# A change to a kernel

A Trainium2 kernel in Tile for eight cores. Each change is traced through the code before it is run; then its result is given, and at the end why.

## The inputs

From the reference program:

~~~python
kernel_name = 'mk_conv_seq_d2_conv_nchw512_3c52a3'
~~~

The reference program's inputs, by name, type and shape, before any split over the cores:

~~~text
x: bfloat16 [8, 512, 32, 32]
L0_conv_gn_scale: bfloat16 [512]
L0_conv_gn_bias: bfloat16 [512]
L0_conv_qkv_w: bfloat16 [1536, 512]
L0_conv_qkv_b: bfloat16 [1536]
L0_conv_proj_w: bfloat16 [512, 512]
L0_conv_proj_b: bfloat16 [512]
L1_conv_Wq: bfloat16 [64, 512]
L1_conv_bq: bfloat16 [64]
L1_conv_Wk: bfloat16 [64, 512]
L1_conv_bk: bfloat16 [64]
L1_conv_Wv: bfloat16 [512, 512]
L1_conv_bv: bfloat16 [512]
L1_conv_gamma: bfloat16 [1]
~~~

## The kernel

This version passes the check below.

~~~python
import concourse.bass as bass
import concourse.tile as tile
from concourse import mybir
from concourse.libnrt import (
    PhysicalAddress,
    get_dma_mask_from_physical,
    logical_to_physical_core_id,
)
from concourse.masks import make_identity
F32 = mybir.dt.float32
BF16 = mybir.dt.bfloat16
I32 = mybir.dt.int32
ALU = mybir.AluOpType
ACTF = mybir.ActivationFunctionType
AX = mybir.AxisListType
ENG = mybir.EngineType
C = 512
N = 1024
CT = 4
HEADS = 8
PAIRS = 4
MT = 8
SCALE = 0.125
NWARM = 12
EV_ACT = (0, 2, 3, 5, 7)
RS_LO = 2.0 ** -60
RS_HI = 2.0 ** 40
def input_shard_spec():
    return {"x": (("core_a", "core_b", "hbm"), None, None, None)}
def kernel(tc, ins, outs):
    nc = tc.nc
    x_d = ins["x"].rearrange("b c h w -> (b c) (h w)")
    out_d = outs[0].rearrange("b c h w -> b c (h w)")
    qkv_w = ins["L0_conv_qkv_w"]
    proj_w = ins["L0_conv_proj_w"]
    PSUM = bass.MemoryType.PSUM
    import contextlib
    es = contextlib.ExitStack()
    with es:
        const = es.enter_context(tc.sbuf_pool(name="const", bufs=1))
        keep = es.enter_context(tc.sbuf_pool(name="keep", bufs=1))
        small = es.enter_context(tc.sbuf_pool(name="small", bufs=4))
        ps0 = contextlib.ExitStack()
        pools = [ps0.enter_context(tc.psum_pool(name="scp", bufs=3)), ps0.enter_context(tc.psum_pool(name="mmp", bufs=2))]
        def sc_tile(dtype=F32, shape=(128, 2, 512)):
            return pools[0].tile(list(shape), dtype, name="sc", tag="sc")
        def mm_tile(shape=(128, 512), dtype=F32):
            return pools[1].tile(list(shape), dtype, name="mm", tag="mm")
        x_sb = keep.tile([128, CT, N], BF16, name="x_sb")
        for t in range(CT):
            eng, u = [(nc.sync, 0), (nc.scalar, 3), (nc.sync, 1), (nc.scalar, 2)][t]
            eng.dma_start(out=x_sb[:, u, :], in_=x_d[u * 128:(u + 1) * 128, :])
        ident = const.tile([128, 128], BF16, name="ident")
        make_identity(nc, ident[:])
        def rows(ap, n):
            return ap.rearrange("(r k) -> r k", r=n)
        vec = const.tile([128, 128], BF16, name="vec")
        nc.vector.memset(vec[:], 0.0)
        vec2 = const.tile([128, 128], BF16, name="vec2")
        nc.vector.memset(vec2[:], 0.0)
        wrm = const.tile([128, 512], BF16, name="wrm")
        nc.vector.memset(wrm[:], 0.0)
        for r0, n, nm in [(0, 4, "L0_conv_gn_scale"), (4, 4, "L0_conv_gn_bias"), (8, 12, "L0_conv_qkv_b")]:
            nc.gpsimd.dma_start(out=vec[r0:r0 + n, :], in_=rows(ins[nm], n))
        gmask = const.tile([128, 128], F32, name="gmask")
        nc.gpsimd.memset(gmask[:], 1.0 / 16.0)
        gview = gmask[:].rearrange("p (b k) -> p b k", b=8)
        nc.gpsimd.affine_select(
            out=gview, in_=gview, pattern=[[-16, 8], [0, 16]], compare_op=ALU.is_ge,
            fill=0.0, base=0, channel_multiplier=1,
        )
        nc.gpsimd.affine_select(
            out=gview, in_=gview, pattern=[[16, 8], [0, 16]], compare_op=ALU.is_ge,
            fill=0.0, base=15, channel_multiplier=-1,
        )
        ones = const.tile([128, 1], F32, name="ones")
        nc.vector.memset(ones[:], 1.0)
        gam = const.tile([128, 1], BF16, name="gam")
        for r0, n, nm in [(0, 4, "L0_conv_proj_b"), (4, 4, "L1_conv_bv")]:
            nc.gpsimd.dma_start(out=vec2[r0:r0 + n, :], in_=rows(ins[nm], n))
        for i, nm in enumerate(["L1_conv_bq", "L1_conv_bk"]):
            nc.gpsimd.dma_start(out=vec2[8:9, i * 64:(i + 1) * 64], in_=rows(ins[nm], 1))
        nc.gpsimd.dma_start(
            out=gam[:], in_=ins["L1_conv_gamma"].rearrange("(a b) -> a b", a=1).broadcast_to([128, 1])
        )
        early = contextlib.ExitStack()
        ep = early.enter_context(tc.sbuf_pool(name="early", bufs=1))
        epe = early.enter_context(tc.sbuf_pool(name="epe", bufs=2))
        wn = ep.tile([128, 12, C], BF16, name="wn")
        qkv_r = qkv_w.rearrange("(t p) c -> p t c", p=128)
        for lo, hi in [(4, 5), (0, 1), (8, 10)]:
            nc.sync.dma_start(out=wn[:, lo:hi, :], in_=qkv_r[:, lo:hi, :])
        wT = ep.tile([128, CT, 12 * 128], BF16, name="wT")
        wpT = keep.tile([128, CT, C], BF16, name="wpT")
        wvT = keep.tile([128, CT, C], BF16, name="wvT")
        wqkT = keep.tile([128, CT, 128], BF16, name="wqkT")
        for lo, hi in ((5, 8), (1, 4), (10, 12)):
            for ct in range(CT):
                nc.sync.dma_start_transpose(
                    wT[:, ct, lo * 128:hi * 128], qkv_w[lo * 128:hi * 128, ct * 128:(ct + 1) * 128]
                )
        for ct in range(CT):
            cs = slice(ct * 128, (ct + 1) * 128)
            nc.sync.dma_start_transpose(wqkT[:, ct, 0:64], ins["L1_conv_Wq"][:, cs])
            nc.sync.dma_start_transpose(wqkT[:, ct, 64:128], ins["L1_conv_Wk"][:, cs])
            nc.sync.dma_start_transpose(wpT[:, ct, :], proj_w[:, cs])
            nc.sync.dma_start_transpose(wvT[:, ct, :], ins["L1_conv_Wv"][:, cs])
        def transpose_w(dst, src, ot, eng, pool_tile):
            ps = pool_tile((128, 4, 128), BF16)
            for ct in range(CT):
                nc.tensor.transpose(ps[:, ct, :], src[:, ot, ct * 128:(ct + 1) * 128], ident[:])
            d = dst[:, :, ot * 128:(ot + 1) * 128]
            if eng == "act":
                nc.scalar.copy(out=d, in_=ps)
            else:
                nc.vector.tensor_copy(out=d, in_=ps)
        def tr_early(shape, dtype):
            return pools[0].tile([128, 4, 128], BF16, name="trw", tag="sc")
        def tr_mm(shape, dtype):
            return pools[1].tile([128, 4, 128], BF16, name="trm", tag="mm")
        nc.scalar.preload_act_table_set("natural_log_exp_and_others")
        vf = const.tile([128, 32], F32, name="vf")
        vf2 = const.tile([128, 16], F32, name="vf2")
        gns, gnb = vf[:, 0:4], vf[:, 4:8]
        qkb = vf[:, 8:16]
        pb, bv1 = vf2[:, 0:4], vf2[:, 4:8]
        bqk1 = vf2[:, 8:9]
        stat = ep.tile([128, CT, 2], F32, name="stat")
        gvar = ep.tile([128, CT], F32, name="gvar")
        gmean = ep.tile([128, CT], F32, name="gmean")
        rstd = ep.tile([128, CT], F32, name="rstd")
        ga = ep.tile([128, CT], F32, name="ga")
        gb = ep.tile([128, CT], F32, name="gb")
        h_sb = ep.tile([128, CT, N], BF16, name="h_sb")
        scr = ep.tile([128, 2, N], BF16, name="scr")
        bvb = const.tile([128, CT], BF16, name="bvb")
        gamf = const.tile([128, 1], F32, name="gamf")
        gbv = const.tile([128, CT], F32, name="gbv")
        bst = ep.tile([128, 3, 2, 6], F32, name="bst")
        def stats_dve(t, hs=(0, 1)):
            for h in hs:
                nc.vector.bn_stats(out=bst[:, t, h, :], in_=x_sb[:, t, h * 512:(h + 1) * 512])
        def stats_fin():
            for t in range(3):
                nc.vector.bn_aggr(out=stat[:, t, :], in_=bst[:, t, 0:(2 if t < 2 else 1), :])
            nc.vector.tensor_mul(out=gvar[:, 0:3], in0=stat[:, 0:3, 0], in1=stat[:, 0:3, 0])
            nc.vector.tensor_add(out=stat[:, 0:3, 1], in0=stat[:, 0:3, 1], in1=gvar[:, 0:3])
            nc.vector.scalar_tensor_tensor(
                out=stat[:, 2, :], in0=stat[:, 2, :], scalar=half[:], in1=sth[:], op0=ALU.mult, op1=ALU.add
            )
        def stats_act(t, dst, lo, hi):
            w = hi - lo
            nc.scalar.activation(
                out=scr[:, 0, 0:w], in_=x_sb[:, t, lo:hi], func=ACTF.Square, scale=1.0 / 32.0, accum_out=dst[:, 1:2]
            )
            nc.scalar.activation(
                out=scr[:, 1, 0:w], in_=x_sb[:, t, lo:hi], func=ACTF.Copy, scale=1.0 / N, accum_out=dst[:, 0:1]
            )
        sth = ep.tile([128, 2], F32, name="sth")
        half = ep.tile([128, 1], F32, name="half")
        nc.vector.memset(half[:], 0.5)
        with tc.manual_schedule(engines={ENG.PE, ENG.DVE, ENG.Activation}):
            wps = mm_tile()
            def warm(n):
                for _ in range(n):
                    nc.tensor.matmul(wps, lhsT=wrm[:, 0:128], rhs=wrm[:], start=True, stop=True)
            warm(NWARM)
            stats_dve(0)
            stats_dve(1)
            stats_act(3, stat[:, 3, :], 0, N)
            stats_dve(2, (0,))
            stats_act(2, sth, 512, N)
            stats_fin()
            transpose_w(wT, wn, 4, "act", tr_early)
            transpose_w(wT, wn, 0, "act", tr_early)
            warm(3)
            vps = tr_early(None, None)
            nc.tensor.transpose(vps[:, 0, :], vec[:], ident[:])
            nc.vector.tensor_copy(out=vf[:], in_=vps[:, 0, 0:32])
            gps = mm_tile((128, 8))
            nc.tensor.matmul(
                gps, lhsT=gmask[:], rhs=stat[:].rearrange("p a b -> p (a b)"), start=True, stop=True
            )
            gst = gps.rearrange("p (a b) -> p a b", b=2)
            nc.vector.tensor_copy(out=gmean[:], in_=gst[:, :, 0])
            nc.vector.tensor_mul(out=gvar[:], in0=gmean[:], in1=gmean[:])
            nc.vector.tensor_sub(out=gvar[:], in0=gst[:, :, 1], in1=gvar[:])
            nc.vector.tensor_scalar(
                out=gvar[:], in0=gvar[:], scalar1=0.0, scalar2=1e-5, op0=ALU.max, op1=ALU.add
            )
            nc.scalar.activation(out=rstd[:], in_=gvar[:], func=ACTF.Ln)
            nc.scalar.activation(out=rstd[:], in_=rstd[:], func=ACTF.Exp, scale=-0.5)
            for ot in (8, 9):
                transpose_w(wT, wn, ot, "act", tr_early)
                warm(2)
            warm(4)
            nc.vector.tensor_mul(out=ga[:], in0=rstd[:], in1=gns)
            nc.vector.tensor_mul(out=gb[:], in0=gmean[:], in1=ga[:])
            nc.vector.tensor_sub(out=gb[:], in0=gnb, in1=gb[:])
            for lo in (0, 512):
                for t in range(CT):
                    if t == 3:
                        nc.scalar.activation(
                            out=h_sb[:, t, lo:lo + 512], in_=x_sb[:, t, lo:lo + 512], func=ACTF.Identity,
                            scale=ga[:, t:t + 1], bias=gb[:, t:t + 1],
                        )
                    else:
                        nc.vector.tensor_scalar(
                            out=h_sb[:, t, lo:lo + 512], in0=x_sb[:, t, lo:lo + 512], scalar1=ga[:, t:t + 1],
                            scalar2=gb[:, t:t + 1], op0=ALU.mult, op1=ALU.add,
                        )
        def vec2_job():
            ps = tr_mm(None, None)
            nc.tensor.transpose(ps[:, 0, :], vec2[:], ident[:])
            nc.vector.tensor_copy(out=vf2[:], in_=ps[:, 0, 0:16])
            nc.vector.tensor_copy(out=bvb[:], in_=vf[:, 16:20])
            nc.vector.tensor_copy(out=gamf[:], in_=gam[:])
            nc.vector.tensor_scalar(out=gbv[:], in0=bv1, scalar1=gamf[:], scalar2=None, op0=ALU.mult)
        q_sb = ep.tile([128, PAIRS, N], BF16, name="q_sb")
        k_sb = ep.tile([128, PAIRS, N], BF16, name="k_sb")
        v_sb = ep.tile([128, MT, HEADS, 65], BF16, name="v_sb")
        nc.gpsimd.memset(v_sb[:, :, :, 64:65], 1.0)
        o_sb = ep.tile([128, 8, C], BF16, name="o_sb")
        x1p = ep.tile([128, CT, 512], F32, name="x1p")
        oT = ep.tile([128, PAIRS, N], BF16, name="oT")
        sums = ep.tile([128, 8, HEADS], F32, name="sums")
        pbe = const.tile([128, CT], F32, name="pbe")
        x1 = keep.tile([128, CT, N], BF16, name="x1")
        q1 = [keep.tile([128, 512], BF16, name=f"q1{i}") for i in range(2)]
        k1 = keep.tile([128, 512], BF16, name="k1")
        def qk1_mm(nh, qkps):
            s = slice(nh * 512, (nh + 1) * 512)
            for ct in range(CT):
                nc.tensor.matmul(
                    qkps[nh], lhsT=wqkT[:, ct, :], rhs=x1[:, ct, s], start=ct == 0, stop=ct == CT - 1
                )
        def k1_ev(nh, qkps):
            nc.scalar.activation(
                out=k1[nh * 64:nh * 64 + 64, :], in_=qkps[nh][64:128, :], func=ACTF.Identity,
                bias=bqk1[64:128, :], scale=1.0,
            )
        def q1_ev(lo, hi, eng, qkps):
            src = qkps[lo // 512][0:64, lo % 512:lo % 512 + hi - lo]
            if eng == "act":
                nc.scalar.activation(
                    out=q1[lo // 512][0:64, lo % 512:lo % 512 + hi - lo], in_=src, func=ACTF.Identity, bias=bqk1[0:64, :], scale=1.0
                )
            else:
                nc.vector.tensor_scalar(
                    out=q1[lo // 512][0:64, lo % 512:lo % 512 + hi - lo], in0=src, scalar1=bqk1[0:64, :], scalar2=None, op0=ALU.add
                )
        def q1_dup(lo, hi):
            t, a, b = q1[lo // 512], lo % 512, lo % 512 + hi - lo
            nc.vector.tensor_copy(out=t[64:128, a:b], in_=t[0:64, a:b])
        def qk_job(ot, lo, hi, act=False):
            dst = q_sb[:, ot, :] if ot < 4 else k_sb[:, ot - 4, :]
            ps = mm_tile((128, hi - lo))
            for ct in range(CT):
                nc.tensor.matmul(
                    ps, lhsT=wT[:, ct, ot * 128:(ot + 1) * 128],
                    rhs=h_sb[:, ct, lo:hi], start=ct == 0, stop=ct == CT - 1,
                )
                if ct == 1:
                    yield
            if act:
                nc.scalar.activation(
                    out=dst[:, lo:hi], in_=ps, func=ACTF.Identity, bias=qkb[:, ot:ot + 1], scale=1.0
                )
            else:
                nc.vector.tensor_scalar(
                    out=dst[:, lo:hi], in0=ps, scalar1=qkb[:, ot:ot + 1], scalar2=None, op0=ALU.add
                )
        def run(g):
            for _ in g:
                pass
        def v_job(mt, half):
            ps = mm_tile((128, 256))
            o0 = 1024 + half * 256
            for ct in range(CT):
                nc.tensor.matmul(
                    ps, lhsT=h_sb[:, ct, mt * 128:(mt + 1) * 128],
                    rhs=wT[:, ct, o0:o0 + 256], start=ct == 0, stop=ct == CT - 1,
                )
            nc.vector.tensor_copy(
                out=v_sb[:, mt, half * 4:half * 4 + 4, 0:64],
                in_=ps.rearrange("p (h d) -> p h d", h=4),
            )
        E_t = {}
        def av_job(p, n2, alloc=mm_tile):
            Ep = E_t[p]
            ps = alloc(shape=(128, 2, 2, 65))
            for a in range(2):
                nt = n2 * 2 + a
                for hd in range(2):
                    for mt in range(MT):
                        nc.tensor.matmul(
                            ps[:, a, hd, :], lhsT=Ep[:, mt, hd, nt * 128:(nt + 1) * 128],
                            rhs=v_sb[:, mt, 2 * p + hd, :], start=mt == 0, stop=mt == MT - 1,
                        )
                if a == 0:
                    yield
            rs = sums[:, 2 * n2:2 * n2 + 2, 2 * p:2 * p + 2]
            nc.vector.reciprocal(out=rs, in_=ps[:, :, :, 64])
            nc.vector.tensor_tensor(
                out=o_sb[:, 2 * n2:2 * n2 + 2, p * 128:(p + 1) * 128].rearrange("p a (h d) -> p a h d", h=2),
                in0=ps[:, :, :, 0:64], in1=rs.unsqueeze(3).broadcast_to([128, 2, 2, 64]), op=ALU.mult,
            )
        def tr_job(p, half, alloc=mm_tile):
            ps = alloc(shape=(128, 512), dtype=BF16)
            for a in range(4):
                nc.tensor.transpose(
                    ps[:, a * 128:(a + 1) * 128], o_sb[:, half * 4 + a, p * 128:(p + 1) * 128], ident[:]
                )
            nc.vector.tensor_copy(out=oT[:, p, half * 512:(half + 1) * 512], in_=ps)
        def proj_job(ot, nh, alloc=mm_tile):
            ps = alloc(shape=(128, 512))
            for ct in range(CT):
                nc.tensor.matmul(
                    ps, lhsT=wpT[:, ct, ot * 128:(ot + 1) * 128],
                    rhs=oT[:, ct, nh * 512:(nh + 1) * 512], start=ct == 0, stop=ct == CT - 1,
                )
            s = slice(nh * 512, (nh + 1) * 512)
            nc.vector.scalar_tensor_tensor(
                out=x1[:, ot, s], in0=ps, scalar=pbe[:, ot:ot + 1], in1=x_sb[:, ot, s],
                op0=ALU.add, op1=ALU.add,
            )
        def pbe_job():
            ps = mm_tile((128, CT))
            for ot in range(CT):
                for ct in range(CT):
                    nc.tensor.matmul(
                        ps[:, ot:ot + 1], lhsT=wpT[:, ct, ot * 128:(ot + 1) * 128],
                        rhs=bvb[:, ct:ct + 1], start=ct == 0, stop=ct == CT - 1,
                    )
            nc.vector.tensor_add(out=pbe[:], in0=ps, in1=pb)
        with tc.manual_schedule(engines={ENG.PE}):
            run(qk_job(4, 0, 256))
            run(qk_job(0, 0, 512, True))
            run(qk_job(4, 256, 512))
            def one(f, *args):
                f(*args)
                yield
            def qk_jobs(p):
                return [
                    (0.53, 2, qk_job(o + p, lo, lo + 512)) for lo in (0, 512) for o in (0, 4)
                ]
            def v_jobs(half):
                return [(0.53, 1, one(v_job, mt, half)) for mt in range(MT)]
            def tr_dma(p, nts):
                for nt in nts:
                    nc.sync.dma_start_transpose(
                        oT[:, p, nt * 128:(nt + 1) * 128], o_sb[:, nt, p * 128:(p + 1) * 128]
                    )
            def av_tr(p, n2):
                yield from av_job(p, n2)
                tr_dma(p, (2 * n2, 2 * n2 + 1))
                yield
            def av_tr_jobs(p):
                return [(0.53, 2, av_tr(p, n2)) for n2 in range(4)]
            def pproj_job(ot):
                ps = mm_tile()
                for ct in range(CT - 1):
                    nc.tensor.matmul(
                        ps, lhsT=wpT[:, ct, ot * 128:(ot + 1) * 128], rhs=oT[:, ct, 0:512],
                        start=ct == 0, stop=ct == CT - 2,
                    )
                nc.vector.scalar_tensor_tensor(
                    out=x1p[:, ot, :], in0=ps, scalar=pbe[:, ot:ot + 1], in1=x_sb[:, ot, 0:512],
                    op0=ALU.add, op1=ALU.add,
                )
            def mix(a, b):
                r, ia, ib = [], 0, 0
                while ia < len(a) or ib < len(b):
                    if ib >= len(b) or (ia < len(a) and ia * len(b) <= ib * len(a)):
                        r.append(a[ia])
                        ia += 1
                    else:
                        r.append(b[ib])
                        ib += 1
                return r
            phases = [
                [(0.53, 2, qk_job(4, 512, 1024)), (0.53, 2, qk_job(0, 512, 1024))]
                + mix(v_jobs(0), qk_jobs(1) + [(0.2, 1, one(vec2_job))]),
                mix(av_tr_jobs(0), qk_jobs(2) + v_jobs(1)[0:4]),
                mix(av_tr_jobs(1), qk_jobs(3) + v_jobs(1)[4:8]),
                av_tr_jobs(2) + [(0.4, 1, one(pbe_job)), (0.8, 1, one(pproj_job, 0)), (0.53, 2, av_job(3, 0))]
                + [(0.8, 1, one(pproj_job, ot)) for ot in range(1, CT)] + [(0.53, 2, av_job(3, 1))],
            ]
            phases = [[(c, g) for c, n, g in ph for _ in range(n)] for ph in phases]
            for p in range(PAIRS):
                E_t[p] = epe.tile([128, MT, 2, N], BF16, name="E", tag="E")
                q = phases[p]
                total = sum(c for c, _ in q)
                done = 0.0
                order = [(mt, nh) for nh in range(2) for mt in range(MT)]
                groups, i = [], 0
                for n in ((2, 3, 3, 3, 3, 2) if p == 0 else (3, 3, 2, 3, 3, 2)):
                    groups.append(order[i:i + n])
                    i += n
                for gi, grp in enumerate(groups):
                    for mt, nh in grp:
                        sc = sc_tile()
                        for hd in range(2):
                            r = slice(hd * 64, hd * 64 + 64)
                            nc.tensor.matmul(
                                sc[:, hd, :], lhsT=k_sb[r, p, mt * 128:(mt + 1) * 128],
                                rhs=q_sb[r, p, nh * 512:(nh + 1) * 512], start=True, stop=True,
                            )
                        nc.scalar.activation(
                            out=E_t[p][:, mt, :, nh * 512:(nh + 1) * 512], in_=sc, func=ACTF.Exp, scale=SCALE
                        )
                    while q and done < total * sum(len(g) for g in groups[:gi + 1]) / 16 - 1e-6:
                        c, g = q.pop(0)
                        next(g, None)
                        done += c
            late_ps = [sc_tile(), sc_tile()]
            def proj_late(ot, cts):
                if ot >= 2 and 0 in cts:
                    nc.tensor.matmul(
                        late_ps[ot // 2][:, ot % 2, :], lhsT=ident[:], rhs=x_sb[:, ot, 512:1024],
                        start=True, stop=False,
                    )
                for ct in cts:
                    nc.tensor.matmul(
                        late_ps[ot // 2][:, ot % 2, :], lhsT=wpT[:, ct, ot * 128:(ot + 1) * 128],
                        rhs=oT[:, ct, 512:1024], start=ct == 0 and ot < 2, stop=ct == CT - 1,
                    )
            def fin_job(ot):
                ps = mm_tile()
                nc.tensor.matmul(
                    ps, lhsT=wpT[:, CT - 1, ot * 128:(ot + 1) * 128], rhs=oT[:, CT - 1, 0:512], start=True, stop=True
                )
                nc.vector.tensor_add(out=x1[:, ot, 0:512], in0=ps, in1=x1p[:, ot, :])
            proj_late(0, range(CT - 1))
            proj_late(1, range(CT - 1))
            run(av_job(3, 2))
            tr_job(3, 0, sc_tile)
            run(av_job(3, 3))
            fin_job(0)
            proj_late(2, range(CT - 1))
            tr_job(3, 1, sc_tile)
            fin_job(1)
            proj_late(3, range(CT - 1))
            fin_job(2)
            fin_job(3)
            smin = small.tile([128, 1], F32, name="smin")
            smax = small.tile([128, 1], F32, name="smax")
            sflat = sums[:].rearrange("p a b -> p (a b)")
            nc.vector.tensor_reduce(out=smin[:], in_=sflat, axis=AX.X, op=ALU.min)
            nc.vector.tensor_reduce(out=smax[:], in_=sflat, axis=AX.X, op=ALU.max)
            ok1 = small.tile([128, 1], F32, name="ok1")
            ok2 = small.tile([128, 1], F32, name="ok2")
            nc.vector.tensor_scalar(out=ok1[:], in0=smin[:], scalar1=RS_LO, scalar2=None, op0=ALU.is_ge)
            nc.vector.tensor_scalar(out=ok2[:], in0=smax[:], scalar1=RS_HI, scalar2=None, op0=ALU.is_le)
            nc.vector.tensor_mul(out=ok1[:], in0=ok1[:], in1=ok2[:])
            fps = sc_tile(shape=(1, 1))
            nc.tensor.matmul(fps, lhsT=ok1[:], rhs=ones[:], start=True, stop=True)
            bad = const.tile([1, 1], I32, name="bad")
            nc.vector.tensor_scalar(out=bad[:], in0=fps, scalar1=127.5, scalar2=None, op0=ALU.is_lt)
            for ot in range(CT):
                proj_late(ot, (CT - 1,))
            for ot in range(CT):
                src, dst = late_ps[ot // 2][:, ot % 2, :], x1[:, ot, 512:1024]
                if ot >= 2:
                    nc.scalar.activation(
                        out=dst, in_=src, func=ACTF.Identity, bias=pbe[:, ot:ot + 1], scale=1.0
                    )
                else:
                    nc.vector.scalar_tensor_tensor(
                        out=dst, in0=src, scalar=pbe[:, ot:ot + 1], in1=x_sb[:, ot, 512:1024],
                        op0=ALU.add, op1=ALU.add,
                    )
            ps0.close()
            pools[:] = [es.enter_context(tc.psum_pool(name="scp1", bufs=2, reuse_waits="tile")), es.enter_context(tc.psum_pool(name="mmp1", bufs=4, reuse_waits="tile"))]
            qkps = [mm_tile(), mm_tile()]
            qk1_mm(0, qkps)
            k1_ev(0, qkps)
            q1_ev(0, 512, "dve", qkps)
            q1_dup(0, 512)
            qk1_mm(1, qkps)
            k1_ev(1, qkps)
            badv = nc.values_load(
                bad[0:1, 0:1],
                skip_runtime_bounds_check_because="the flag is the 0 or 1 of a comparison",
            )
        with tc.If(badv > 0, name="truemax"):
            o_flat = o_sb[:].rearrange("p a c -> p (a c)")
            q_flat = q_sb[:].rearrange("p a n -> p (a n)")
            k_flat = k_sb[:].rearrange("p a n -> p (a n)")
            v_flat = v_sb[:].rearrange("p m h d -> p m (h d)")
            with tc.For_i(0, PAIRS, 1) as pi, tc.For_i(0, 8, 1) as ni:
                qs = small.tile([128, 128], BF16, name="qs")
                ks = small.tile([128, N], BF16, name="ks")
                nc.vector.tensor_copy(out=qs[:], in_=q_flat[:, bass.ds(pi * N + ni * 128, 128)])
                nc.vector.tensor_copy(out=ks[:], in_=k_flat[:, bass.ds(pi * N, N)])
                for h2 in range(2):
                    r = slice(h2 * 64, h2 * 64 + 64)
                    sc = sc_tile()
                    for mh in range(2):
                        nc.tensor.matmul(
                            sc[:, mh, :], lhsT=qs[r, :],
                            rhs=ks[r, mh * 512:(mh + 1) * 512], start=True, stop=True,
                        )
                    nm = small.tile([128, 1], F32, name="nm")
                    nc.vector.tensor_reduce(out=nm[:], in_=sc, axis=AX.XY, op=ALU.max)
                    nc.vector.tensor_scalar(out=nm[:], in0=nm[:], scalar1=-SCALE, scalar2=None, op0=ALU.mult)
                    P = small.tile([128, N], BF16, name="Pf")
                    sm = small.tile([128, 1], F32, name="smf")
                    nc.scalar.activation(
                        out=P[:].rearrange("p (a b) -> p a b", a=2), in_=sc, func=ACTF.Exp,
                        scale=SCALE, bias=nm[:], accum_out=sm[:],
                    )
                    nc.vector.reciprocal(out=sm[:], in_=sm[:])
                    PTp = pools[0].tile([128, MT, 128], BF16, name="ptf", tag="sc")
                    for mt in range(MT):
                        nc.tensor.transpose(PTp[:, mt, :], P[:, mt * 128:(mt + 1) * 128], ident[:])
                    PTs = small.tile([128, MT, 128], BF16, name="PTs")
                    nc.vector.tensor_copy(out=PTs[:], in_=PTp)
                    ps = mm_tile((128, 64))
                    for mt in range(MT):
                        nc.tensor.matmul(
                            ps, lhsT=PTs[:, mt, :], rhs=v_flat[:, mt, bass.ds(pi * 130 + h2 * 65, 64)],
                            start=mt == 0, stop=mt == MT - 1,
                        )
                    nc.vector.tensor_scalar(
                        out=o_flat[:, bass.ds(ni * C + pi * 128 + h2 * 64, 64)], in0=ps,
                        scalar1=sm[:], scalar2=None, op0=ALU.mult,
                    )
            for p in range(PAIRS):
                for half in range(2):
                    tr_job(p, half)
            for nh in range(2):
                for ot in range(CT):
                    proj_job(ot, nh)
            qk1_mm(0, qkps)
            qk1_mm(1, qkps)
            for nh in range(2):
                k1_ev(nh, qkps)
            q1_ev(0, 512, "dve", qkps)
            q1_dup(0, 512)
        early.close()
        late = es.enter_context(tc.sbuf_pool(name="late", bufs=1, reuse_waits="tile"))
        latp = es.enter_context(tc.sbuf_pool(name="latp", bufs=4, reuse_waits="tile"))
        rx = late.tile([128, CT, 7, N], BF16, name="rx")
        v1T = late.tile([128, MT, C], BF16, name="v1T")
        PT = late.tile([128, MT, N], BF16, name="PT")
        o_t = late.tile([128, CT, N], BF16, name="o_t")
        with tc.manual_schedule(engines={ENG.PE, ENG.DVE, ENG.Activation}):
            def v1T_job(ot, half):
                ps = mm_tile((128, 4, 128))
                for a in range(4):
                    mt = half * 4 + a
                    for ct in range(CT):
                        nc.tensor.matmul(
                            ps[:, a, :], lhsT=x1[:, ct, mt * 128:(mt + 1) * 128],
                            rhs=wvT[:, ct, ot * 128:(ot + 1) * 128], start=ct == 0, stop=ct == CT - 1,
                        )
                nc.scalar.copy(out=v1T[:, half * 4:half * 4 + 4, ot * 128:(ot + 1) * 128], in_=ps)
            sm_t = {}
            def s1_job(nt):
                sc = sc_tile()
                for mh in range(2):
                    r = slice(mh * 64, mh * 64 + 64)
                    nc.tensor.matmul(
                        sc[:, mh, :], lhsT=q1[nt // 4][r, nt % 4 * 128:(nt % 4 + 1) * 128],
                        rhs=k1[r, :], start=True, stop=True,
                    )
                nm = small.tile([128, 1], F32, name="nm1")
                nc.vector.tensor_reduce(out=nm[:], in_=sc, axis=AX.XY, op=ALU.max, negate=True)
                sm_t[nt] = (sc, nm)
            def e1_job(nt):
                sc, nm = sm_t[nt]
                P = latp.tile([128, N], BF16, name="P")
                sm = small.tile([128, 1], F32, name="sm1")
                nc.scalar.activation(
                    out=P[:].rearrange("p (a b) -> p a b", a=2), in_=sc, func=ACTF.Exp,
                    scale=1.0, bias=nm[:], accum_out=sm[:],
                )
                sm_t[nt] = (P, sm)
            def n1_job(nt):
                P, sm = sm_t[nt]
                nc.vector.reciprocal(out=sm[:], in_=sm[:])
                nc.vector.tensor_scalar(
                    out=P[:], in0=P[:], scalar1=sm[:], scalar2=gamf[:], op0=ALU.mult, op1=ALU.mult
                )
            def t1_job(nt):
                P, _ = sm_t[nt]
                tp = mm_tile((128, 8, 128), BF16)
                for mt in range(MT):
                    nc.tensor.transpose(tp[:, mt, :], P[:, mt * 128:(mt + 1) * 128], ident[:])
                s = slice(nt * 128, (nt + 1) * 128)
                if nt in EV_ACT:
                    nc.scalar.copy(out=PT[:, :, s], in_=tp)
                else:
                    nc.vector.tensor_copy(out=PT[:, :, s], in_=tp)
            def av1_job(ot, lo, hi):
                ps = mm_tile((128, hi - lo))
                for mt in range(MT):
                    nc.tensor.matmul(
                        ps, lhsT=v1T[:, mt, ot * 128:(ot + 1) * 128], rhs=PT[:, mt, lo:hi],
                        start=mt == 0, stop=mt == MT - 1,
                    )
                nc.vector.scalar_tensor_tensor(
                    out=o_t[:, ot, lo:hi], in0=ps, scalar=gbv[:, ot:ot + 1],
                    in1=x1[:, ot, lo:hi], op0=ALU.add, op1=ALU.add,
                )
            s1_job(0)
            s1_job(1)
            q1_ev(512, 1024, "act", qkps)
            e1_job(0)
            v1T_job(0, 0)
            e1_job(1)
            v1T_job(0, 1)
            n1_job(0)
            q1_dup(512, 1024)
            s1_job(2)
            v1T_job(1, 0)
            t1_job(0)
            v1T_job(1, 1)
            n1_job(1)
            t1_job(1)
            e1_job(2)
            s1_job(3)
            n1_job(2)
            av1_job(0, 0, 256)
            e1_job(3)
            s1_job(4)
            av1_job(1, 0, 256)
            t1_job(2)
            e1_job(4)
            n1_job(3)
            s1_job(5)
            v1T_job(2, 0)
            t1_job(3)
            e1_job(5)
            n1_job(4)
            s1_job(6)
            av1_job(0, 256, 512)
            t1_job(4)
            e1_job(6)
            n1_job(5)
            s1_job(7)
            av1_job(1, 256, 512)
            t1_job(5)
            e1_job(7)
            n1_job(6)
            v1T_job(2, 1)
            t1_job(6)
            av1_job(0, 512, 768)
            n1_job(7)
            av1_job(1, 512, 768)
            t1_job(7)
            av1_job(2, 0, 256)
            av1_job(2, 256, 512)
            av1_job(0, 768, 1024)
            av1_job(1, 768, 1024)
            v1T_job(3, 0)
            av1_job(2, 512, 768)
            v1T_job(3, 1)
            av1_job(2, 768, 1024)
            av1_job(3, 0, 256)
            av1_job(3, 256, 512)
            av1_job(3, 512, 768)
            av1_job(3, 768, 1024)
        pieces = [
            (0, 0, 256),
            (1, 0, 256),
            (0, 256, 512),
            (1, 256, 512),
            (0, 512, 768),
            (1, 512, 768),
            (2, 0, 256),
            (2, 256, 512),
            (0, 768, 1024),
            (1, 768, 1024),
            (2, 512, 768),
            (2, 768, 1024),
            (3, 0, 256),
            (3, 256, 512),
            (3, 512, 768),
            (3, 768, 1024),
        ]
        with tc.collective(replica_groups=[list(range(8))], shared_outs=[rx[:]], sems=len(pieces)) as cc:
            for arm in tc.SwitchCoreId([ENG.Pool, ENG.SP], n=256):
                rank = arm.logical % 8
                root = logical_to_physical_core_id(arm.logical - rank, arm.node_id_4)
                pa = PhysicalAddress.from_phys(root, node_id=arm.node_id_4)
                mask = get_dma_mask_from_physical(arm.pa.phys, root)
                if rank == 0:
                    cc.wait_entry_barrier(synchronizes=[rx[:]])
                for sem, (ot, lo, hi) in zip(cc.sems, pieces):
                    ch = slice(ot * 128, (ot + 1) * 128)
                    if rank == 0:
                        nc.sync.dma_start(out=out_d[0, ch, lo:hi], in_=o_t[:, ot, lo:hi])
                        ninc = sum(
                            bin(get_dma_mask_from_physical(
                                logical_to_physical_core_id(arm.logical + r, arm.node_id_4), root)).count("1")
                            for r in range(1, 8)
                        )
                        cc.wait_inc(sem, ninc, acquire=[rx[:, ot, :, lo:hi]])
                        nc.sync.dma_start(
                            out=out_d[1:8, ch, lo:hi].rearrange("b p n -> p b n"), in_=rx[:, ot, :, lo:hi]
                        )
                    else:
                        cc.remote_dma(
                            rx[:, ot, rank - 1, lo:hi], o_t[:, ot, lo:hi], remote_sem=sem,
                            pid=pa.pnc, routing_id=pa.rid, dma_engine_mask=mask,
                        )
~~~

## The check

Each version is built for the chip and then run in the instruction-level simulator with its race detector on. The run must end, and the outputs must be finite and agree with the reference within bounds. A version can fail by a data race, a semaphore race, a deadlock, NaN or inf, wrong values, a read of memory that it has not written, or a refusal by the build. The simulator fills memory that was never written with NaN and refuses most reads of bytes that still belong to an earlier tile. Tile gives a tile its slot at its first write; tiles of one tag take their slots in the order in which the code first writes them, while other ready work may be reordered; a deadlock over slots is found when the kernel is built.

## Change 1, to the kernel above

~~~diff
--- before.py
+++ after.py
@@ -47,9 +47,11 @@
         def mm_tile(shape=(128, 512), dtype=F32):
             return pools[1].tile(list(shape), dtype, name="mm", tag="mm")
         x_sb = keep.tile([128, CT, N], BF16, name="x_sb")
-        for t in range(CT):
-            eng, u = [(nc.sync, 0), (nc.scalar, 3), (nc.sync, 1), (nc.scalar, 2)][t]
-            eng.dma_start(out=x_sb[:, u, :], in_=x_d[u * 128:(u + 1) * 128, :])
+        for eng, u, lo, hi in [
+            (nc.sync, 3, 0, N), (nc.scalar, 0, 0, 512), (nc.sync, 0, 512, N), (nc.sync, 1, 0, 512), (nc.sync, 2, 0, N),
+            (nc.sync, 1, 512, N),
+        ]:
+            eng.dma_start(out=x_sb[:, u, lo:hi], in_=x_d[u * 128:(u + 1) * 128, lo:hi])
         ident = const.tile([128, 128], BF16, name="ident")
         make_identity(nc, ident[:])
         def rows(ap, n):
@@ -86,10 +88,11 @@
         early = contextlib.ExitStack()
         ep = early.enter_context(tc.sbuf_pool(name="early", bufs=1))
         epe = early.enter_context(tc.sbuf_pool(name="epe", bufs=2))
-        wn = ep.tile([128, 12, C], BF16, name="wn")
+        wn = ep.tile([128, 4, C], BF16, name="wn")
+        WN = {4: 0, 0: 1, 8: 2, 9: 3}
         qkv_r = qkv_w.rearrange("(t p) c -> p t c", p=128)
         for lo, hi in [(4, 5), (0, 1), (8, 10)]:
-            nc.sync.dma_start(out=wn[:, lo:hi, :], in_=qkv_r[:, lo:hi, :])
+            nc.sync.dma_start(out=wn[:, WN[lo]:WN[lo] + hi - lo, :], in_=qkv_r[:, lo:hi, :])
         wT = ep.tile([128, CT, 12 * 128], BF16, name="wT")
         wpT = keep.tile([128, CT, C], BF16, name="wpT")
         wvT = keep.tile([128, CT, C], BF16, name="wvT")
@@ -108,7 +111,7 @@
         def transpose_w(dst, src, ot, eng, pool_tile):
             ps = pool_tile((128, 4, 128), BF16)
             for ct in range(CT):
-                nc.tensor.transpose(ps[:, ct, :], src[:, ot, ct * 128:(ct + 1) * 128], ident[:])
+                nc.tensor.transpose(ps[:, ct, :], src[:, WN[ot], ct * 128:(ct + 1) * 128], ident[:])
             d = dst[:, :, ot * 128:(ot + 1) * 128]
             if eng == "act":
                 nc.scalar.copy(out=d, in_=ps)
@@ -126,6 +129,9 @@
         pb, bv1 = vf2[:, 0:4], vf2[:, 4:8]
         bqk1 = vf2[:, 8:9]
         stat = ep.tile([128, CT, 2], F32, name="stat")
+        msq = ep.tile([128, 2], F32, name="msq")
+        gmsq = ep.tile([128, CT], F32, name="gmsq")
+        gms = ep.tile([128, CT], F32, name="gms")
         gvar = ep.tile([128, CT], F32, name="gvar")
         gmean = ep.tile([128, CT], F32, name="gmean")
         rstd = ep.tile([128, CT], F32, name="rstd")
@@ -136,18 +142,15 @@
         bvb = const.tile([128, CT], BF16, name="bvb")
         gamf = const.tile([128, 1], F32, name="gamf")
         gbv = const.tile([128, CT], F32, name="gbv")
-        bst = ep.tile([128, 3, 2, 6], F32, name="bst")
+        bst = ep.tile([128, 2, 2, 6], F32, name="bst")
         def stats_dve(t, hs=(0, 1)):
             for h in hs:
                 nc.vector.bn_stats(out=bst[:, t, h, :], in_=x_sb[:, t, h * 512:(h + 1) * 512])
         def stats_fin():
-            for t in range(3):
-                nc.vector.bn_aggr(out=stat[:, t, :], in_=bst[:, t, 0:(2 if t < 2 else 1), :])
-            nc.vector.tensor_mul(out=gvar[:, 0:3], in0=stat[:, 0:3, 0], in1=stat[:, 0:3, 0])
-            nc.vector.tensor_add(out=stat[:, 0:3, 1], in0=stat[:, 0:3, 1], in1=gvar[:, 0:3])
-            nc.vector.scalar_tensor_tensor(
-                out=stat[:, 2, :], in0=stat[:, 2, :], scalar=half[:], in1=sth[:], op0=ALU.mult, op1=ALU.add
-            )
+            for t in range(2):
+                nc.vector.bn_aggr(out=stat[:, t, :], in_=bst[:, t, :, :])
+            nc.vector.tensor_mul(out=msq[:], in0=stat[:, 0:2, 0], in1=stat[:, 0:2, 0])
+            nc.vector.tensor_add(out=stat[:, 0:2, 1], in0=stat[:, 0:2, 1], in1=msq[:])
         def stats_act(t, dst, lo, hi):
             w = hi - lo
             nc.scalar.activation(
@@ -156,9 +159,6 @@
             nc.scalar.activation(
                 out=scr[:, 1, 0:w], in_=x_sb[:, t, lo:hi], func=ACTF.Copy, scale=1.0 / N, accum_out=dst[:, 0:1]
             )
-        sth = ep.tile([128, 2], F32, name="sth")
-        half = ep.tile([128, 1], F32, name="half")
-        nc.vector.memset(half[:], 0.5)
         with tc.manual_schedule(engines={ENG.PE, ENG.DVE, ENG.Activation}):
             wps = mm_tile()
             def warm(n):
@@ -168,8 +168,7 @@
             stats_dve(0)
             stats_dve(1)
             stats_act(3, stat[:, 3, :], 0, N)
-            stats_dve(2, (0,))
-            stats_act(2, sth, 512, N)
+            stats_act(2, stat[:, 2, :], 0, N)
             stats_fin()
             transpose_w(wT, wn, 4, "act", tr_early)
             transpose_w(wT, wn, 0, "act", tr_early)
@@ -177,38 +176,42 @@
             vps = tr_early(None, None)
             nc.tensor.transpose(vps[:, 0, :], vec[:], ident[:])
             nc.vector.tensor_copy(out=vf[:], in_=vps[:, 0, 0:32])
-            gps = mm_tile((128, 8))
+            gps = mm_tile((128, CT, 2))
             nc.tensor.matmul(
-                gps, lhsT=gmask[:], rhs=stat[:].rearrange("p a b -> p (a b)"), start=True, stop=True
-            )
-            gst = gps.rearrange("p (a b) -> p a b", b=2)
-            nc.vector.tensor_copy(out=gmean[:], in_=gst[:, :, 0])
-            nc.vector.tensor_mul(out=gvar[:], in0=gmean[:], in1=gmean[:])
-            nc.vector.tensor_sub(out=gvar[:], in0=gst[:, :, 1], in1=gvar[:])
+                gps.rearrange("p a b -> p (a b)"), lhsT=gmask[:], rhs=stat[:].rearrange("p a b -> p (a b)"),
+                start=True, stop=True,
+            )
+            nc.vector.tensor_copy(out=gmean[:], in_=gps[:, :, 0])
+            nc.vector.tensor_mul(out=gmsq[:], in0=gmean[:], in1=gmean[:])
+            nc.vector.tensor_sub(out=gvar[:], in0=gps[:, :, 1], in1=gmsq[:])
             nc.vector.tensor_scalar(
                 out=gvar[:], in0=gvar[:], scalar1=0.0, scalar2=1e-5, op0=ALU.max, op1=ALU.add
             )
+            nc.vector.tensor_mul(out=gms[:], in0=gmean[:], in1=gns)
             nc.scalar.activation(out=rstd[:], in_=gvar[:], func=ACTF.Ln)
             nc.scalar.activation(out=rstd[:], in_=rstd[:], func=ACTF.Exp, scale=-0.5)
+            nc.vector.tensor_mul(out=ga[:], in0=rstd[:], in1=gns)
+            nc.vector.tensor_mul(out=gb[:], in0=rstd[:], in1=gms[:])
+            nc.vector.tensor_sub(out=gb[:], in0=gnb, in1=gb[:])
+            def h_job(t, lo):
+                if t == 3 and lo == 0:
+                    nc.scalar.activation(
+                        out=h_sb[:, t, lo:lo + 512], in_=x_sb[:, t, lo:lo + 512], func=ACTF.Identity,
+                        scale=ga[:, t:t + 1], bias=gb[:, t:t + 1],
+                    )
+                else:
+                    nc.vector.tensor_scalar(
+                        out=h_sb[:, t, lo:lo + 512], in0=x_sb[:, t, lo:lo + 512], scalar1=ga[:, t:t + 1],
+                        scalar2=gb[:, t:t + 1], op0=ALU.mult, op1=ALU.add,
+                    )
+            for t in (0, 1, 2, 3):
+                h_job(t, 0)
             for ot in (8, 9):
                 transpose_w(wT, wn, ot, "act", tr_early)
                 warm(2)
             warm(4)
-            nc.vector.tensor_mul(out=ga[:], in0=rstd[:], in1=gns)
-            nc.vector.tensor_mul(out=gb[:], in0=gmean[:], in1=ga[:])
-            nc.vector.tensor_sub(out=gb[:], in0=gnb, in1=gb[:])
-            for lo in (0, 512):
-                for t in range(CT):
-                    if t == 3:
-                        nc.scalar.activation(
-                            out=h_sb[:, t, lo:lo + 512], in_=x_sb[:, t, lo:lo + 512], func=ACTF.Identity,
-                            scale=ga[:, t:t + 1], bias=gb[:, t:t + 1],
-                        )
-                    else:
-                        nc.vector.tensor_scalar(
-                            out=h_sb[:, t, lo:lo + 512], in0=x_sb[:, t, lo:lo + 512], scalar1=ga[:, t:t + 1],
-                            scalar2=gb[:, t:t + 1], op0=ALU.mult, op1=ALU.add,
-                        )
+            for t in range(CT):
+                h_job(t, 512)
         def vec2_job():
             ps = tr_mm(None, None)
             nc.tensor.transpose(ps[:, 0, :], vec2[:], ident[:])
@@ -228,6 +231,21 @@
         x1 = keep.tile([128, CT, N], BF16, name="x1")
         q1 = [keep.tile([128, 512], BF16, name=f"q1{i}") for i in range(2)]
         k1 = keep.tile([128, 512], BF16, name="k1")
+        v1T = keep.tile([128, MT, C], BF16, name="v1T")
+        def v1T_mm(ot, half, ps):
+            for a in range(4):
+                mt = half * 4 + a
+                for ct in range(CT):
+                    nc.tensor.matmul(
+                        ps[:, a, :], lhsT=x1[:, ct, mt * 128:(mt + 1) * 128],
+                        rhs=wvT[:, ct, ot * 128:(ot + 1) * 128], start=ct == 0, stop=ct == CT - 1,
+                    )
+        def v1T_ev(ot, half, ps):
+            nc.scalar.copy(out=v1T[:, half * 4:half * 4 + 4, ot * 128:(ot + 1) * 128], in_=ps)
+        def v1T_job(ot, half):
+            ps = mm_tile((128, 4, 128))
+            v1T_mm(ot, half, ps)
+            v1T_ev(ot, half, ps)
         def qk1_mm(nh, qkps):
             s = slice(nh * 512, (nh + 1) * 512)
             for ct in range(CT):
@@ -252,9 +270,9 @@
         def q1_dup(lo, hi):
             t, a, b = q1[lo // 512], lo % 512, lo % 512 + hi - lo
             nc.vector.tensor_copy(out=t[64:128, a:b], in_=t[0:64, a:b])
-        def qk_job(ot, lo, hi, act=False):
+        def qk_job(ot, lo, hi, act=False, alloc=mm_tile):
             dst = q_sb[:, ot, :] if ot < 4 else k_sb[:, ot - 4, :]
-            ps = mm_tile((128, hi - lo))
+            ps = alloc(shape=(128, hi - lo))
             for ct in range(CT):
                 nc.tensor.matmul(
                     ps, lhsT=wT[:, ct, ot * 128:(ot + 1) * 128],
@@ -273,17 +291,21 @@
         def run(g):
             for _ in g:
                 pass
-        def v_job(mt, half):
-            ps = mm_tile((128, 256))
+        def v_job(m2, half):
+            ps = mm_tile((128, 2, 256))
             o0 = 1024 + half * 256
-            for ct in range(CT):
-                nc.tensor.matmul(
-                    ps, lhsT=h_sb[:, ct, mt * 128:(mt + 1) * 128],
-                    rhs=wT[:, ct, o0:o0 + 256], start=ct == 0, stop=ct == CT - 1,
-                )
+            for a in range(2):
+                mt = m2 * 2 + a
+                for ct in range(CT):
+                    nc.tensor.matmul(
+                        ps[:, a, :], lhsT=h_sb[:, ct, mt * 128:(mt + 1) * 128],
+                        rhs=wT[:, ct, o0:o0 + 256], start=ct == 0, stop=ct == CT - 1,
+                    )
+                if a == 0:
+                    yield
             nc.vector.tensor_copy(
-                out=v_sb[:, mt, half * 4:half * 4 + 4, 0:64],
-                in_=ps.rearrange("p (h d) -> p h d", h=4),
+                out=v_sb[:, m2 * 2:m2 * 2 + 2, half * 4:half * 4 + 4, 0:64],
+                in_=ps.rearrange("p a (h d) -> p a h d", h=4),
             )
         E_t = {}
         def av_job(p, n2, alloc=mm_tile):
@@ -333,10 +355,11 @@
                         rhs=bvb[:, ct:ct + 1], start=ct == 0, stop=ct == CT - 1,
                     )
             nc.vector.tensor_add(out=pbe[:], in0=ps, in1=pb)
+        with tc.manual_schedule(engines={ENG.PE, ENG.DVE, ENG.Activation}):
+            run(qk_job(0, 0, 512, True))
+            run(qk_job(4, 0, 256))
         with tc.manual_schedule(engines={ENG.PE}):
-            run(qk_job(4, 0, 256))
-            run(qk_job(0, 0, 512, True))
-            run(qk_job(4, 256, 512))
+            run(qk_job(4, 256, 512, alloc=sc_tile))
             def one(f, *args):
                 f(*args)
                 yield
@@ -345,7 +368,7 @@
                     (0.53, 2, qk_job(o + p, lo, lo + 512)) for lo in (0, 512) for o in (0, 4)
                 ]
             def v_jobs(half):
-                return [(0.53, 1, one(v_job, mt, half)) for mt in range(MT)]
+                return [(0.53, 2, v_job(m2, half)) for m2 in range(MT // 2)]
             def tr_dma(p, nts):
                 for nt in nts:
                     nc.sync.dma_start_transpose(
@@ -381,8 +404,8 @@
             phases = [
                 [(0.53, 2, qk_job(4, 512, 1024)), (0.53, 2, qk_job(0, 512, 1024))]
                 + mix(v_jobs(0), qk_jobs(1) + [(0.2, 1, one(vec2_job))]),
-                mix(av_tr_jobs(0), qk_jobs(2) + v_jobs(1)[0:4]),
-                mix(av_tr_jobs(1), qk_jobs(3) + v_jobs(1)[4:8]),
+                mix(av_tr_jobs(0), qk_jobs(2) + v_jobs(1)[0:2]),
+                mix(av_tr_jobs(1), qk_jobs(3) + v_jobs(1)[2:4]),
                 av_tr_jobs(2) + [(0.4, 1, one(pbe_job)), (0.8, 1, one(pproj_job, 0)), (0.53, 2, av_job(3, 0))]
                 + [(0.8, 1, one(pproj_job, ot)) for ot in range(1, CT)] + [(0.53, 2, av_job(3, 1))],
             ]
@@ -471,14 +494,17 @@
                         op0=ALU.add, op1=ALU.add,
                     )
             ps0.close()
-            pools[:] = [es.enter_context(tc.psum_pool(name="scp1", bufs=2, reuse_waits="tile")), es.enter_context(tc.psum_pool(name="mmp1", bufs=4, reuse_waits="tile"))]
+            mmp1 = es.enter_context(tc.psum_pool(name="mmp1", bufs=4, reuse_waits="tile"))
+            pools[:] = [es.enter_context(tc.psum_pool(name="scp1", bufs=2, reuse_waits="tile")), mmp1]
             qkps = [mm_tile(), mm_tile()]
             qk1_mm(0, qkps)
+            q1_ev(0, 256, "dve", qkps)
+            q1_dup(0, 256)
             k1_ev(0, qkps)
-            q1_ev(0, 512, "dve", qkps)
-            q1_dup(0, 512)
             qk1_mm(1, qkps)
             k1_ev(1, qkps)
+            v00 = mm_tile((128, 4, 128))
+            v1T_mm(0, 0, v00)
             badv = nc.values_load(
                 bad[0:1, 0:1],
                 skip_runtime_bounds_check_because="the flag is the 0 or 1 of a comparison",
@@ -516,7 +542,7 @@
                         nc.tensor.transpose(PTp[:, mt, :], P[:, mt * 128:(mt + 1) * 128], ident[:])
                     PTs = small.tile([128, MT, 128], BF16, name="PTs")
                     nc.vector.tensor_copy(out=PTs[:], in_=PTp)
-                    ps = mm_tile((128, 64))
+                    ps = sc_tile(shape=(128, 64))
                     for mt in range(MT):
                         nc.tensor.matmul(
                             ps, lhsT=PTs[:, mt, :], rhs=v_flat[:, mt, bass.ds(pi * 130 + h2 * 65, 64)],
@@ -536,26 +562,16 @@
             qk1_mm(1, qkps)
             for nh in range(2):
                 k1_ev(nh, qkps)
-            q1_ev(0, 512, "dve", qkps)
-            q1_dup(0, 512)
+            q1_ev(0, 256, "dve", qkps)
+            q1_dup(0, 256)
+            v1T_mm(0, 0, v00)
         early.close()
         late = es.enter_context(tc.sbuf_pool(name="late", bufs=1, reuse_waits="tile"))
         latp = es.enter_context(tc.sbuf_pool(name="latp", bufs=4, reuse_waits="tile"))
         rx = late.tile([128, CT, 7, N], BF16, name="rx")
-        v1T = late.tile([128, MT, C], BF16, name="v1T")
         PT = late.tile([128, MT, N], BF16, name="PT")
         o_t = late.tile([128, CT, N], BF16, name="o_t")
         with tc.manual_schedule(engines={ENG.PE, ENG.DVE, ENG.Activation}):
-            def v1T_job(ot, half):
-                ps = mm_tile((128, 4, 128))
-                for a in range(4):
-                    mt = half * 4 + a
-                    for ct in range(CT):
-                        nc.tensor.matmul(
-                            ps[:, a, :], lhsT=x1[:, ct, mt * 128:(mt + 1) * 128],
-                            rhs=wvT[:, ct, ot * 128:(ot + 1) * 128], start=ct == 0, stop=ct == CT - 1,
-                        )
-                nc.scalar.copy(out=v1T[:, half * 4:half * 4 + 4, ot * 128:(ot + 1) * 128], in_=ps)
             sm_t = {}
             def s1_job(nt):
                 sc = sc_tile()
@@ -606,9 +622,11 @@
                 )
             s1_job(0)
             s1_job(1)
+            q1_ev(256, 512, "act", qkps)
+            q1_dup(256, 512)
             q1_ev(512, 1024, "act", qkps)
             e1_job(0)
-            v1T_job(0, 0)
+            v1T_ev(0, 0, v00)
             e1_job(1)
             v1T_job(0, 1)
             n1_job(0)
~~~

### Trace

1. The diff in order.
 - `x_sb` loads: six DMAs by (u, lo, hi).
 - `wn`: 12 blocks become 4, indexed through `WN`.
 - Statistics: `msq`, `gmsq`, `gms` added; `bst` shrinks; `sth` and `half` go; channel tile 2 is summed wholly on ScalarE.
 - Group norm: `gps` becomes (128, CT, 2), `gb` is formed from `gms`, and `h_job` is split around the transposes of 8 and 9.
 - `v1T` moves from `late` to `keep`, with `v1T_mm` and `v1T_ev`.
 - `qk_job` gains `alloc`; `v_job` covers two mt and yields; the first qk jobs are reordered and one takes tag "sc".
 - `mmp1` opens before `scp1`; `q1_ev` is cut to 256 columns; `v00` is held across the `If`.
 - The fallback's `ps` takes tag "sc"; the late list evicts columns 256:512 and then `v00`.

2. Does every byte of `x_sb` get loaded? u=3 and u=2 take 0:N. u=0 takes 0:512 and 512:N, and u=1 takes 0:512 and 512:N. Source and destination use the same slice, so all 4×1024 columns are covered.

3. Does `WN` match its readers? Load (4,5) goes to 0:1, (0,1) to 1:2, and (8,10) to 2:4. The calls use ot 4, 0, 8, 9, reading slots 0, 1, 2, 3. Other ot ranges come by DMA transpose into `wT`. Consistent.

4. Statistics. `stats_act(2, stat[:, 2, :], 0, N)` gives sum((x/32)²) = E[x²] and sum(x/1024) = mean, because N=1024. `stats_fin` turns tiles 0 and 1 into mean and var+mean². `bst[:, t, :, :]` is two 6-wide records, both written by `stats_dve(t)`. All eight `stat` columns are written before the `gmask` matmul. `half` has no reader left: in `v_job` and `tr_job` it is a parameter.

5. Group norm. `gps[:, :, 1]` minus `gmsq` has one PSUM input, which the Trainium skill's PSUM page permits for VectorE (two would fail). `gb = gnb - rstd*(mean*scale)` equals the earlier formula. `gns` lies in `vf`, whose copy precedes the `gms` multiply.
 Can the fixed orders cycle? ScalarE: squares and sums, copies of 4 and 0, Ln, Exp, h(3,0), copies of 8 and 9. VectorE makes `gvar` before Ln and `ga`, `gb` after Exp; h(3,0) waits only on those. PE places transposes 8 and 9 after the `gps` matmul. No edge points backward.

6. First qk jobs and slots. Tag "mm" has 2 slots: `wps` and `gps`. `wps` is last written by `warm(4)`, before `qk_job(0,0,512,True)`, and `gps` is released after the `gvar` subtraction; both precede their successors. `qk_job(4,256,512)` takes one of 3 "sc" slots left by the five trw tiles, all evicted by copies already issued. `sc_tile` accepts `shape=`. k columns 0:512 and q columns 0:512 are written before the first scores.

7. `v_job` by hand. `ps` is 2×256×4 = 2048 bytes, one bank. Groups a=0 and a=1 run in sequence, so the second start clears bits of a finished group without harming data. First `next` stops after a=0; the second evicts and ends; the list holds each generator twice.
 Phase 0 total: 2.12 + 4.24 + 4.24 + 0.2 = 10.8. After group 0 the target is 1.35, so three pops run and `qk_job(4,512,1024)` is complete before mt=4 is scored. After group 1 the target 3.375 completes `qk_job(0,512,1024)`, ahead of nh=1. In the last group the target is the total less 1e-6, so the queue empties.
 Half 0 is complete before `av_job(0)`. Half 1 gets m2 0,1 in phase 1 and 2,3 in phase 2, before `av_job(2)` in phase 3. Only one mm tile is open at a time.

8. Space. At the peak of the early section `v1T` adds 8·512·2 = 8192 bytes, while `wn` falls from 12288 to 4096, also 8192. With 32-byte padding, `bst` drops 160 to 96, `sth` and `half` free 64, and three new tiles add 96: net −32 bytes. Since the previous total fitted, this one does. Its bytes: const about 2720, keep 36864, small about 27648, early about 78800, epe 65536, near 211570 against about 212,800. The late section loses 8192 from `late` as `keep` gains it.

9. PSUM after `ps0.close()`. `mmp1` 4 banks plus `scp1` 2×2 banks is 8. `mmp1` now starts on banks that held sc tiles, possibly `late_ps`. Could `qk1_mm(0)` wait for ever? `late_ps` is read by evictions issued earlier, which depend only on earlier work; the wait is met.

10. Held tiles: `qkps[0]`, `qkps[1]` and `v00` occupy three of four mm slots through the `If`. Does the fallback starve? `tr_job` and `proj_job` use one mm tile each and evict it, so the fourth slot turns over. In the loop, `sc`, `ptf` and `ps` share two sc slots: `ps` takes the slot of `sc` once the max and Exp have read it, both earlier than `ps`; the next `sc` takes the slot of `ptf`, freed by the `PTs` copy. No circular wait.

11. Fallback values. After `proj_job` rewrites `x1`, the branch repeats both `qk1_mm`, `k1_ev`, `q1_ev(0,256)`, the dup, and `v1T_mm(0,0,v00)`. Columns 256:512 of `q1[0]` are evicted after the `If`, from whichever `qkps[0]` is current. `v1T_mm(0,0)` reads `x1` columns 0:512, written by the four `fin_job`s on the ordinary path.

12. Late list. `s1_job(0)` and `s1_job(1)` read q1 columns 0:128 and 128:256, in both partition halves, all written and duplicated. `s1_job(2)` starts at 256, after `q1_ev(256,512)` and `q1_dup(256,512)`. On ScalarE that eviction is first, so VectorE's dup cannot block it. `v1T_ev(0,0,v00)` precedes `av1_job(0,...)`. `v1T_job(0,1)` has the fourth slot; `v1T_job(1,0)` gets one freed by q1 evictions already issued.

13. Same bank, two engines: VectorE reads `qkps[0][0:64]` and ScalarE reads `[64:128]`. Those are different quadrants, which the Trainium skill's PSUM page measures as clean, and Tile also orders bank overlaps.

14. No fault was found. The riskiest access is `v00` kept live across the `If`; it closes by the branch's own `v1T_mm(0, 0, v00)` and the free fourth mm slot. The forecast is a pass.

Verdict before the run: it passes the check (chance of passing: 86 in 100).

### Result

The version passed the check.

## Why change 1 passed

A near version deadlocked:

~~~text
concourse.bass_interp.DeadlockException: Deadlock detected!
Tile mm_1552 (needed by I-1503, BassTileLoopBlock from kernel.py::509) is waiting for a slot of tag 'mm' (without tag= or offset=, a tile's tag is its name) of pool 'mmp1' (bufs=4); only 3 of that tag's slots are held (by mm_1463, mm_1464, mm_1477), but this control-flow block can't start until as many are free as its body uses.
If the tiles on a line above must be live at the same time, raise bufs= for their tag or give some of them another tag.
Core 0 deadlocked waiting for tile slot mm_1552 (space=PSUM, bytes=262144, tag=Some("mm_mmp1_1461")) in instruction I-1503
[cut]
~~~

From that version to this one (the hunks that bear on the fault; 14 others are left out):

~~~diff
--- before.py
+++ after.py
@@ -535,5 +543,5 @@
                     PTs = small.tile([128, MT, 128], BF16, name="PTs")
                     nc.vector.tensor_copy(out=PTs[:], in_=PTp)
-                    ps = mm_tile((128, 64))
+                    ps = sc_tile(shape=(128, 64))
                     for mt in range(MT):
                         nc.tensor.matmul(
~~~

The easiest place to break was the fallback's `For_i` body. Change 1 keeps `v00` live across the `If`, beside the two `qkps` tiles, so three of `mmp1`'s four "mm" slots are held there. The near version still had `ps = mm_tile((128, 64))` in that body. Its message names three holders, mm_1463, mm_1464 and mm_1477 (likely `qkps` and `v00`), and a BassTileLoopBlock waiting for mm_1552.

The deciding rule comes from the message: this control-flow block, whose body uses none of the three held tiles, cannot start until as many slots are free as its body uses. The body traces `ps` twice, once for each value of `h2`, and the message shows that the one free slot, 4 − 3, is fewer than it asks for. The holders are still needed after the block, so nothing can free them.

`ps = sc_tile(shape=(128, 64))` takes "mm" out of the loop body. Both slots of the new `scp1` are free there, and `sc`, `ptf` and `ps` follow one another through them.

The original kernel had the same `mm_tile` line and was safe: only the two `qkps` tiles were held, which left two slots. `tr_job` and `proj_job` still use "mm" inside the `If` but outside the loop, and the pass shows one free slot is accepted there.

On a chip. No chip run of this version is shown, and a pass in the simulator leaves that open.

The trace in hindsight. The forecast was right. Step 10 decided it: it found the three held tiles and the move of `ps` to "sc", but closed on slots turning over one after another and did not consider that a loop block needs its slots free before it starts. The result settles that doubt for this version.

Step 8 has false figures. "small about 27648" is 4 × 6656 = 26624; "early about 78800" is 78592; "near 211570" is therefore 2720 + 36864 + 26624 + 78592 + 65536 = 210336. The total still fits under about 212,800, and the net change of −32 bytes is right. The phase counts in step 7 recount correctly.

To carry over. When a PSUM tile is newly held across an `If` that contains a loop whose body uses none of the held tiles, count the slots of its tag left free and compare them with the slots of that tag that the loop body uses, because the block needs them free before it starts. The body that passed traces six "sc" tiles and starts with two free slots, all that the tag has.
